# A change to a kernel

A Trainium2 kernel in raw Bass. Each change is traced through the code before it is run; then its result is given, and at the end why.

## The inputs

From the reference program:

~~~python
kernel_name = 'mk_early_fusion_d1_tok_img768_r4_623f56'
~~~

The reference program's inputs, by name, type and shape:

~~~text
x: float32 [32, 3, 112, 112]
txt: float32 [32, 32, 192]
L0_tok_pl_w: float32 [192, 3, 16, 16]
L0_tok_pl_b: float32 [192]
L0_tok_pl_dw: float32 [192, 1, 3, 3]
L0_tok_pl_pw: float32 [192, 192, 1, 1]
L0_tok_pl_pwb: float32 [192]
L0_tok_pg_w1: float32 [192, 768, 1, 1]
L0_tok_pg_b1: float32 [192]
L0_tok_pg_dw: float32 [192, 1, 3, 3]
L0_tok_pg_pw: float32 [192, 192, 1, 1]
L0_tok_pg_pwb: float32 [192]
L0_tok_pg_w2: float32 [192, 192, 1, 1]
L0_tok_pg_b2: float32 [192]
L0_tok_alpha: float32 [1, 192, 1, 1]
L0_tok_f1_dw: float32 [192, 1, 3, 3]
L0_tok_f1_pw: float32 [192, 192, 1, 1]
L0_tok_f1_pwb: float32 [192]
L0_tok_f2_dw: float32 [192, 1, 3, 3]
L0_tok_f2_pw: float32 [192, 192, 1, 1]
L0_tok_f2_pwb: float32 [192]
L0_tok_f3_dw: float32 [192, 1, 3, 3]
L0_tok_f3_pw: float32 [192, 192, 1, 1]
L0_tok_f3_pwb: float32 [192]
L0_tok_ln_g: float32 [192]
L0_tok_ln_b: float32 [192]
L0_tok_cls: float32 [1, 1, 192]
L0_attn_w_norm1: float32 [192]
L0_attn_W_in: float32 [384, 192]
L0_attn_W_gate: float32 [384, 192]
L0_attn_W_xproj: float32 [128, 384]
L0_attn_W_dt: float32 [384, 96]
L0_attn_b_dt: float32 [384]
L0_attn_A_log: float32 [384, 16]
L0_attn_D_skip: float32 [384]
L0_attn_W_out: float32 [192, 384]
L0_attn_w_ffn_norm: float32 [192]
L0_attn_W_up: float32 [512, 192]
L0_attn_W_gate_ffn: float32 [512, 192]
L0_attn_W_down: float32 [192, 512]
L0_ffn_ln1_g: float32 [192]
L0_ffn_ln1_b: float32 [192]
L0_ffn_in_proj_w: float32 [576, 192]
L0_ffn_in_proj_b: float32 [576]
L0_ffn_out_proj_w: float32 [192, 192]
L0_ffn_out_proj_b: float32 [192]
L0_ffn_ln2_g: float32 [192]
L0_ffn_ln2_b: float32 [192]
L0_ffn_router_w: float32 [8, 192]
L0_ffn_router_b: float32 [8]
L0_ffn_w1: float32 [8, 192, 768]
L0_ffn_b1: float32 [8, 768]
L0_ffn_w2: float32 [8, 768, 192]
L0_ffn_b2: float32 [8, 192]
~~~

## The kernel

This version passes the check below. Parts that the changes do not touch are left out, as marked.

~~~python
import itertools
from contextlib import ExitStack
import numpy as np
import concourse.bass as bass
from concourse import mybir
F32 = mybir.dt.float32
BF16 = mybir.dt.bfloat16
I32 = mybir.dt.int32
ALU = mybir.AluOpType
ACT = mybir.ActivationFunctionType
AX = mybir.AxisListType
B = 32
D = 192
HD = D // 2
# ... lines 15 to 17 left out
S = 1 + PATCHES + TXT
# ... lines 19 to 22 left out
class Own:
    def __init__(self, eng, sem, base=0):
        self.eng, self.sem, self.base, self.n = eng, sem, base, 0
# ... lines 26 to 29 left out
    def need(self, n):
        self.eng.wait_ge(self.sem, self.base + n)
class Stage:
    pass
def stack(base, *tensors):
    at = {}
    for name, size in tensors:
        at[name] = base
        base += -(-size // 32) * 32
    return at, base
# ... lines 40 to 63 left out
V_N = 129
CH = 4
IM = B // CH
NP = IM * PATCHES
# ... lines 68 to 78 left out
def tokenizer(nc, ctx, at, ps, H, vec, ident, eye, xcol, w_pl, w_pg, had, pw_mix, w96, vecs, pwb_row, lng_row, lnb_row, cls_row, txt):
    if True:
        def sb(name, shape, dt=F32):
            return nc.alloc_sbuf_tensor_at(name, shape, dt, offset=at[name])
        sems = []
        def sem(name):
            sems.append(ctx.enter_context(nc.semaphore(name)))
            return sems[-1]
# ... lines 87 to 98 left out
        L2 = sb("L2", [HD, 2, CH, NP])
# ... lines 100 to 104 left out
        TWO, PAIRS = ROW * GRID + PATCHES, IM // 2
        T0 = P1[0:TWO].rearrange("p k n -> p (k n)")[:, 0:CH * PAIRS * D].rearrange("p (b c) -> p b c", b=CH * PAIRS)
        rows = sb("rows", [TWO, 3, D])
# ... lines 108 to 144 left out
        def dw(eng, own, src, dst, tiles, c, col, done, given=None, read=None, tap=tap, parts=TAP_PARTS):
            part = src.shape[0]
            for k in tiles:
                if given is not None:
                    eng.wait_ge(*given(k))
                for t in range(9):
                    if t == 8 and read is not None:
                        eng.wait_ge(*read(k))
                    w = vec[0:part, col + 9 * k + t:col + 9 * k + t + 1]
                    for a, b in parts:
                        cols = slice(a * GRID, b * GRID)
                        acc = flat(psF[0:part, cols])
# ... lines 157 to 160 left out
                        else:
                            i = eng.scalar_tensor_tensor(flat(dst[:, k, cols]) if t == 8 else acc, tap(src, k, c, t, a, b), w, acc,
# ... lines 163 to 165 left out
            eng.sem_inc(done, 1)
# ... lines 167 to 195 left out
        def tensor(pe, tail):
# ... lines 197 to 233 left out
            for w in range(WAVES):
# ... lines 235 to 279 left out
                if w == WAVES - 2:
                    pe.wait_ge(s_r1, CH)
                    tail("first gates")
# ... lines 283 to 298 left out
        def scalar(act, tail):
# ... lines 300 to 303 left out
            for k, row in enumerate((pwb_row, lng_row, lnb_row)):
                act.dma_start(rows[:, k, :], row.rearrange("(a c) -> a c", a=1).broadcast_to([TWO, D])).then_inc(s_rows, 16)
# ... lines 306 to 347 left out
            for w in range(WAVES):
# ... lines 349 to 363 left out
                if w < CH:
# ... lines 365 to 368 left out
                    for k in range(2):
                        act.activation(L2[:, k, w, :], psA[0:HD, k, 0:NP], ACT.Identity,
# ... lines 371 to 403 left out
                if w == WAVES - 2:
                    tail("first gates")
                if w == CH - 2:
                    diagonals()
        def vector(v, tail):
# ... lines 409 to 416 left out
            def take_rows(c):
                for n in range(c * FILLS, (c + 1) * FILLS):
                    v.wait_ge(s_f[2], n + 1)
                    v.tensor_tensor(T0[:, 2 * n:2 * n + 2, :], f3_bank[n % 2].rearrange("p (j c) -> p j c", j=2),
                                    rows[:, 0:1, :].broadcast_to([TWO, 2, D]), ALU.add).then_inc(s_t0, 1)
# ... lines 422 to 428 left out
                for b in range(c * PAIRS, (c + 1) * PAIRS):
                    i = own.did(v.scalar_tensor_tensor(T0[:, b, :], T0[:, b, :], mv[:, b, 0:1], rows[:, 1, :], ALU.subtract, ALU.mult))
                own.need(i)
            def norm_rows(c):
                v.wait_ge(s_rs, c + 1)
                for b in range(c * PAIRS, (c + 1) * PAIRS):
                    i = v.scalar_tensor_tensor(T0[:, b, :], T0[:, b, :], rs[:, b:b + 1], rows[:, 2, :], ALU.mult, ALU.add)
# ... lines 436 to 473 left out
            tail("last rows")
            norm_rows(CH - 1)
        def gpsimd(g, tail):
            own = Own(g, s_ownp)
            def roots(c):
                g.wait_ge(s_mv, (c + 1) * PAIRS)
                a = slice(c * PAIRS, (c + 1) * PAIRS)
# ... lines 481 to 498 left out
            for w in range(WAVES):
# ... lines 500 to 514 left out
                if 0 <= w - 2 < CH:
                    c = w - 2
                    g.wait_ge(s_r2, c + 1)
                    for k in range(2):
                        i = g.tensor_tensor(by_images(PF[2], k, c), L2[:, k, c, :].rearrange("p (r i c) -> p r i c", i=IM, r=GRID),
# ... lines 520 to 528 left out
G = 4
N = G * S
ROUNDS = B // G
INNER = 384
NI = INNER // 128
STATE = 16
FFN = 512
NF = FFN // 128
EXPERTS = 8
TILES = B * S * 2 // 128 + EXPERTS - 1
RW = 208
CAP = -(-B * S // 128) * 128
BUCKET_ROWS = EXPERTS * CAP + 8 * 128
def at_least(eng, sem, value):
    if not isinstance(value, int) or value > 0:
        eng.wait_ge(sem, value)
HEADS = 12
DH = 16
DFF = 768
KF = DFF // 128
# ... lines 549 to 551 left out
def attention_front(nc, ctx, at, ps, H, vec, ident, w_qk, w_v, w_ao, w_r, rows_c, cst):
    def sb(name, shape, dt=F32):
        return nc.alloc_sbuf_tensor_at(name, shape, dt, offset=at[name])
    def sem(name):
        return ctx.enter_context(nc.semaphore(name))
# ... lines 557 to 560 left out
    kB = sb("kB", [128, 2, 3, G, 4, S]); V = sb("V", [S, 2, G, HEADS, DH + 1]); XS = sb("XS", [S, 2, G, RW]); inc = sb("c_inc", [S, EXPERTS, G + 1])
# ... lines 562 to 568 left out
    def loads(sp):
        for dst, src in ((wqk, w_qk), (wv, w_v), (wao, w_ao), (wr, w_r), (cs, cst)):
            sp.dma_start(dst[:], src).then_inc(s_w, 16)
        sp.dma_start(bro[:], rows_c.rearrange("(a n) -> a n", a=1).broadcast_to([S, 2 * D + EXPERTS])).then_inc(s_w, 16)
# ... lines 573 to 604 left out
    def project(pe, name, m_, done):
        for k in range(2):
            mm = pe.matmul(ps[:, BANKS[name], 0:N], wqk[:, k, m_, :], x2T[:, k, :], start=k == 0, stop=k == 1)
        mm.then_inc(done, 1)
# ... lines 609 to 628 left out
    def keep_keys(act, j, par, m_, place):
        act.wait_ge(s_k, j * 3 + (m_ + 1))
        for h in range(4):
            c = slice(32 * h, 32 * h + 32)
# ... lines 633 to 652 left out
def mamba(nc, ctx, block, at, ps, tok, fr, H, vec, ident, w_zg, w_x, w_dt, a_log, w_o, w_ug, w_dn, bc_d, xs):
    if True:
        def sb(name, shape, dt=F32):
            return nc.alloc_sbuf_tensor_at(name, shape, dt, offset=at[name])
        def sem(name):
            return ctx.enter_context(nc.semaphore(name))
        mv = sb("b_mv", [S, B, 2]); root = sb("b_root", [S, 2, B]); nb = sb("b_nb", [S, 2, B]); negm = sb("b_negm", [S, B])
        st = sb("b_st", [S, IM, 6]); r1, r12, nb1, nb12 = root[:, 0, :], root[:, 1, :], nb[:, 0, :], nb[:, 1, :]
        wzg = sb("wzg", [128, 3, INNER]); wx = sb("wx", [128, NI, 128]); wdt = sb("wdt", [HD, INNER])
        wo = sb("wo", [128, NI, D]); wug = sb("wug", [128, 3, FFN]); wdn = sb("wdn", [128, NF, D])
        A = sb("A", [128, NI, STATE])
        zero = sb("b_zero", [128, RW])
        s_w = sem("b_w"); s_wA = sem("b_wA"); s_wo = sem("b_wo"); s_wug = sem("b_wug"); s_cst = sem("b_cst"); s_zero = sem("b_zs"); s_zf = sem("b_zf")
# ... lines 666 to 671 stand in the diff
        sg = sb("sg", [128, 2, N]); z = sb("z", [128, 2, NI * N]); dtin = sb("dtin", [HD, N])
# ... lines 673 to 679 stand in the diff
        ss = sb("b_ss", [S, G]); ms = sb("b_ms", [S, G]); rr = sb("b_rr", [S, G])
        SIDE, SIDE0, BANK_A, BANK_S, BANK_Y = 2, 6, 0, 2, 4
        HALF = NI * N // 2
        s_A = sem("b_A"); s_A2 = sem("b_A2"); s_r1 = sem("b_r1s")
        s_hn = sem("b_hn"); s_tr = sem("b_tr"); s_hT = sem("b_hT"); s_gt = sem("b_gt"); s_zi = sem("b_zi")
        s_sg = sem("b_sg"); s_z = sem("b_z"); s_xp = sem("b_xp"); s_dtin = sem("b_dtin")
# ... lines 686 to 692 stand in the diff
        hs = ps[:, BANK_S:BANK_S + 2, :].rearrange("p a b -> p (a b)")[:, 0:NI * N]
        PIECES = ((0, 0, 0, N), (0, 1, N, HALF), (1, 1, HALF, 2 * N), (1, 2, 2 * N, 3 * N))
        def f2(t):
            return t.rearrange("p a b -> p (a b)")
        SIDE_TILES = [("O0", 0, s_x1, 2, 1), ("O1", 0, s_x1, 2, 2), ("RT0", 1, s_hT, 2, 1), ("RT1", 1, s_hT, 2, 2),
                      ("RG0", 1, s_z, 3, 1), ("RI0", 1, s_z, 3, 1), ("RG1", 1, s_z, 3, 2), ("RI1", 1, s_z, 3, 2),
                      ("RG2", 1, s_z, 3, 3), ("RI2", 1, s_z, 3, 3), ("X", 1, s_dtin, 1, 1),
                      ("PT0", 0, s_hfT, 2, 1), ("PT1", 0, s_hfT, 2, 2), ("D0", 1, s_xd, 3, 1), ("D1", 1, s_xd, 3, 2),
                      ("D2", 1, s_xd, 3, 3), ("G0", 0, s_av, 4, 1), ("U0", 0, s_av, 4, 1),
                      ("G1", 0, s_av, 4, 2), ("U1", 0, s_av, 4, 2), ("G2", 0, s_av, 4, 3), ("U2", 0, s_av, 4, 3),
# ... lines 703 to 707 left out
        WIDE.update(N0=BANK_Y, N1=BANK_Y + 1)
# ... lines 709 to 712 left out
        def program(engine, scan_first, step, pre, post, ending, side_first=False, done=(), late=lambda: None):
# ... lines 714 to 722 left out
            for s in range(STATE):
                if s not in done:
# ... lines 725 to 728 left out
            late()
# ... lines 730 to 735 left out
                turn(last, 1, s, True, True, False)
            ending(last)
        @block.sync
        def _(sp):
            def tail(point):
                if point == "stages over":
                    for dst, src in ((wzg, w_zg), (wx, w_x), (wdt, w_dt)):
                        sp.dma_start(dst[:], src).then_inc(s_w, 16)
                if point == "last sums":
# ... lines 745 to 750 stand in the diff
                sp.wait_ge(s_BCs, j + 1)
                if j >= 2:
                    sp.wait_ge(s_bx, (j - 1) * STATE)
# ... lines 754 to 763 stand in the diff
                    sp.wait_ge(s_zero, 1)
# ... lines 765 to 777 stand in the diff
            def free(name, mine, other):
                n = PLACE[name]
                side = SIDE_TILES[n][1]
                for back in range(1, len(SIDE_TILES) // SIDE + 1):
                    k = n - SIDE * back
                    _, kind, s_free, per, at = SIDE_TILES[k]
                    index = mine if kind == side else other
                    if index is None:
                        continue
                    if k < 0:
# ... lines 788 to 791 left out
            def turn(src, names, done, mine, other):
                for k in range(2):
# ... lines 794 to 796 left out
                    mm.then_inc(done, 1)
            def pair(banks, w, x, m, done):
                c_ = slice(m * 128, (m + 1) * 128)
                for k in range(2):
                    pe.matmul(ps[:, banks[k], 0:N], w[:, k, c_], x[:, 0, :], start=True, stop=False)
                for k in range(2):
                    half = slice(64 * k, 64 * k + 64)
                    pe.matmul(ps[:, banks[k], 0:N], w[half, 2, c_], x[half, 1, :], start=False, stop=True).then_inc(done[k], 1)
            def step_size(name, m, j, other):
                free(name, j, other)
                pe.matmul(ps[:, bank(name), 0:N], wdt[:, m * 128:(m + 1) * 128], dtin[:], start=True, stop=True).then_inc(s_dtp, 1)
            def pre(j, par, s, other):
                if s == 2:
                    pe.wait_ge(s_hn, j + 1)
                    turn(hn, ("RT0", "RT1"), s_tr, j, other)
                if s in (3, 4, 5):
# ... lines 813 to 817 left out
                    pair((bank(f"RG{m}"), bank(f"RI{m}")), wzg, hT, m, (s_gt, s_zi))
                if s == 6:
                    pe.wait_ge(s_z, j * 3 + 3)
                    free("X", j, other)
                    for k in range(NI):
                        mm = pe.matmul(ps[:, bank("X"), 0:N], wx[:, k, :], z[:, par, k * N:(k + 1) * N],
                                       start=k == 0, stop=k == NI - 1)
# ... lines 825 to 831 left out
            def post(p, par, s, other):
                if s == 1:
                    pe.wait_ge(s_y, p + 1)
                    for h in range(2):
                        free(f"O{h}", p, other)
                        for q in range(2):
                            c = (2 * h + q) * S
                            for k in range(NI):
                                mm = pe.matmul(ps[0:S, bank(f"O{h}"), q * D:(q + 1) * D], y[:, k * N + c:k * N + c + S], wo[:, k, :],
                                               start=k == 0, stop=k == NI - 1)
# ... lines 842 to 859 left out
                        if not is_last(p):
                            free(f"N{h}", p, other)
                        for q in range(2):
                            c = (2 * h + q) * S
                            for k in range(NF):
                                mm = pe.matmul(ps[0:S, wide(f"N{h}", p), q * D:(q + 1) * D], av[:, k, c:c + S], wdn[:, k, :],
                                               start=k == 0, stop=k == NF - 1)
                        mm.then_inc(s_dn, 1)
            def first():
                pe.wait_ge(tok.s_t0, CH * IM // 4)
                pe.sem_inc(s_left, 1)
                pe.wait_ge(s_cst, 2)
            def add_y(i, par, s):
                pe.wait_ge(s_hc, i * STATE + (s + 1))
                if s == 0:
                    at_least(pe, s_y, i)
                if s == STATE - 1:
                    if isinstance(i, int) and i == 0:
                        pe.wait_ge(s_skip, 1)
                    for h, m, a, b in PIECES:
                        pe.matmul(ps[:, BANK_Y + h, a - h * HALF:b - h * HALF], skip[:, m, :], z[:, par, a:b], start=False, stop=False)
                for h in range(2):
                    mm = pe.matmul(ps[:, BANK_Y + h, 0:HALF], ident[:], f2(hc[:, s % LONG])[:, h * HALF:(h + 1) * HALF],
                                   start=s == 0, stop=s == STATE - 1)
                mm.then_inc(s_ys, 1)
            def step(i, par, s, last):
                add_y(i, par, s)
            def late():
                pe.wait_ge(s_wo, 32)
                pe.wait_ge(s_wug, 16)
            EARLY = (2, 3, 4)
            def tail(point):
                for s in {"first gates": (2, 3), "second gates": (4,)}[point]:
                    pre(0, 0, s, None)
# ... lines 894 to 918 left out
            program(pe, first, step, pre, post, ending, side_first=True, done=EARLY, late=late)
        @block.scalar
        def _(act):
            def keep_turned(dst, names, v_, done, kept, j):
                high = slice(64, 128)
                act.wait_ge(done, j * 2 + 1)
                act.activation(dst[:, 0, :], ps[:, bank(names[0]), 0:N], ACT.Identity, bias=0.0, scale=vec[:, v_:v_ + 1]).then_inc(kept, 1)
                act.wait_ge(done, j * 2 + 2)
                for rows in (high, slice(0, 64)):
                    a = act.activation(dst[rows, 1, :], ps[high, bank(names[1]), 0:N], ACT.Identity, bias=0.0, scale=vec[high, v_ + 1:v_ + 2])
# ... lines 929 to 932 left out
            def softplus_in(j, m):
                act.wait_ge(s_dtp, j * 3 + (m + 1))
                act.activation(rl[:, m, :], ps[:, bank(f"D{m}"), 0:N], ACT.Relu, bias=vec[:, V_B_DT + m:V_B_DT + m + 1])
                act.activation(ax[:, m, :], ps[:, bank(f"D{m}"), 0:N], ACT.Abs, bias=vec[:, V_B_DT + m:V_B_DT + m + 1]).then_inc(s_xd, 1)
            def logarithm(j):
                act.wait_ge(s_u, j + 1)
                act.activation(f2(lnw[:]), f2(u[:]), ACT.Ln, bias=1.0).then_inc(s_c1, 1)
            def pre(j, par, s, other):
                if s == 1:
                    if isinstance(j, int) and j == 0:
                        act.wait_ge(s_r1, 1)
                    for q in range(G):
                        h_, b = rows_of(j, q)
                        a = act.activation(hn[:, q, :], h_, ACT.Identity, bias=nb12[:, b], scale=r12[:, b])
                    a.then_inc(s_hn, 1)
                if s == 2:
                    keep_turned(hT, ("RT0", "RT1"), V_H_NORM, s_tr, s_hT, j)
                if s in (3, 4, 5):
# ... lines 951 to 954 left out
                    act.activation(sg[:, m % 2, :], ps[:, bank(f"RG{m}"), 0:N], ACT.Tanh, scale=0.5).then_inc(s_sg, 1)
                if s == 6:
                    act.wait_ge(s_xp, j + 1)
                    at_least(act, s_bd, j * 16)
                    act.activation(BCs[:], ps[96:96 + 2 * STATE, bank("X"), 0:N], ACT.Copy).then_inc(s_BCs, 1)
                    act.activation(dtin[:], ps[0:HD, bank("X"), 0:N], ACT.Copy).then_inc(s_dtin, 1)
# ... lines 961 to 963 left out
                if s == 9:
                    softplus_in(j, 2)
                    act.wait_ge(s_xd, j * 3 + 3)
                    act.activation(f2(u[:]), f2(ax[:]), ACT.Exp, scale=-1.0).then_inc(s_u, 1)
# ... lines 968 to 997 left out
            def decays(i, par, t):
                for h, parts in ((0, ((0, 0, G, 0), (1, 0, G // 2, N))), (1, ((1, G // 2, G, 0), (2, 0, G, N // 2)))):
                    at_least(act, s_scan, 2 * (i * STATE + t) + (h - 1))
# ... lines 1001 to 1007 left out
                    a.then_inc(s_ab, 1)
            def first():
# ... lines 1010 to 1018 left out
            def drain(p):
                act.wait_ge(s_ys, p * STATE + STATE)
                act.activation(y[:].rearrange("p (a n) -> p a n", a=2), ps[:, BANK_Y:BANK_Y + 2, 0:HALF], ACT.Copy).then_inc(s_y, 1)
            def step(i, par, s, last):
# ... lines 1023 to 1026 left out
                if s == 3 and isinstance(i, int) and i == 0:
                    act.wait_ge(s_bx, 1)
                    for m in range(NI):
                        a = act.activation(skip[:, m, :], ident[:], ACT.Copy, scale=vec[:, V_DSKIP + m:V_DSKIP + m + 1])
                    a.then_inc(s_skip, 1)
            def late():
                act.wait_ge(s_r1, CH)
            def tail(point):
                for s in {"first gates": (1, 2, 3), "second gates": (4,)}[point]:
# ... lines 1036 to 1054 left out
            program(act, first, step, pre, post, ending, side_first=True, done=(1, 2, 3, 4), late=late)
        @block.vector
        def _(v):
# ... lines 1058 to 1060 left out
            def chunk_stats(c):
                a = slice(c * IM, (c + 1) * IM)
# ... lines 1063 to 1074 left out
            def pre(j, par, s, other):
                if s in (3, 4, 5):
# ... lines 1077 to 1079 left out
                    v.scalar_tensor_tensor(z[:, par, m * N:(m + 1) * N], sg[:, m % 2, :], 1.0, ps[:, bank(f"RI{m}"), 0:N],
                                           ALU.add, ALU.mult).then_inc(s_z, 1)
                if s == 10 and isinstance(j, int) and j == 0:
                    v.wait_ge(s_u, 1)
                    v.tensor_scalar(f2(ax[:]), f2(u[:]), 1.0, -1.0, ALU.add, ALU.add).then_inc(s_w1, 1)
                    v.wait_ge(s_w1, 1)
                    v.tensor_tensor(f2(ax[:]), f2(u[:]), f2(ax[:]), ALU.subtract).then_inc(s_sp, 1)
                    v.wait_ge(s_sp, 1)
                    v.tensor_tensor(f2(ax[:]), f2(ax[:]), f2(rl[:]), ALU.add).then_inc(s_sp, 1)
# ... lines 1089 to 1091 left out
                    v.tensor_tensor(f2(dt[:, par]), f2(ax[:]), f2(lnw[:]), ALU.add).then_inc(s_dt, 1)
# ... lines 1093 to 1107 left out
                    v.scalar_tensor_tensor(av[:, m, :], th[:, m % 2, :], 0.5, ps[:, wide(f"U{m}", p), 0:N], ALU.mult, ALU.mult).then_inc(s_av, 1)
                if s in (14, 15):
                    h = s - 14
                    if h == 0:
                        v.wait_ge(s_add, p + 1)
                    v.wait_ge(s_dn, p * 2 + (h + 1))
                    v.tensor_tensor(H[:, bass.ds(p * G + 2 * h, 2), :], x1[:, 2 * h:2 * h + 2, :],
                                    ps[0:S, wide(f"N{h}", p), 0:2 * D].rearrange("p (j c) -> p j c", j=2), ALU.add).then_inc(s_H, 1)
            def scan(i, t):
                for h in range(2):
# ... lines 1118 to 1124 stand in the diff
            def first():
                v.sem_inc(s_left, 1)
                scan(0, 0)
# ... lines 1128 to 1136 stand in the diff
                if point == "last but one taps":
                    v.wait_ge(tok.s_cls, 32)
                    chunk_stats(0)
                    v.wait_ge(s_w, 48)
                    v.tensor_scalar(wzg[:, 1, :], wzg[:, 1, :], 0.5, None, ALU.mult)
                    v.tensor_scalar(wzg[64:128, 2, :], wzg[64:128, 2, :], 0.5, None, ALU.mult).then_inc(s_cst, 1)
                if point == "last wave":
                    v.wait_ge(tok.s_lr, CH - 1)
                    pre(0, 0, 3, None)
                if point == "last taps":
                    pre(0, 0, 4, None)
                if point == "last rows":
# ... lines 1149 to 1180 left out
            program(v, first, step, pre, post, ending, done=(3, 4, 5, 6))
        @block.gpsimd
        def _(g):
            def chunk_roots(c):
                a = slice(c * IM, (c + 1) * IM)
# ... lines 1186 to 1188 left out
                g.tensor_tensor(nb[:, :, a], root[:, :, a], negm[:, a].rearrange("p (a b) -> p a b", a=1).broadcast_to([S, 2, IM]),
                                ALU.mult).then_inc(s_r1, 1)
            def pre(j, par, s, other):
                if s in (10, 11) and isinstance(j, int) and j == 0:
                    return
                if s == 10:
                    g.tensor_scalar(f2(ax[:]), f2(u[:]), 1.0, -1.0, ALU.add, ALU.add).then_inc(s_w1, 1)
                    g.wait_ge(s_w1, j + 1)
                    g.tensor_tensor(f2(ax[:]), f2(u[:]), f2(ax[:]), ALU.subtract).then_inc(s_sp, 1)
                    g.wait_ge(s_sp, j * 2 + 1)
                    g.tensor_tensor(f2(ax[:]), f2(ax[:]), f2(rl[:]), ALU.add).then_inc(s_sp, 1)
                if s == 11:
                    g.wait_ge(s_c1, j + 1)
                    g.wait_ge(s_sp, j * 2 + 2)
                    g.tensor_tensor(f2(dt[:, par]), f2(ax[:]), f2(lnw[:]), ALU.add).then_inc(s_dt, 1)
                    g.wait_ge(s_dt, j + 1)
                    g.tensor_tensor(f2(dtz[:, par]), f2(dt[:, par]), z[:, par, :], ALU.mult).then_inc(s_dtz, 1)
            def post(p, par, s, other):
                if s == 4:
                    g.wait_ge(s_ms, p + 1)
                    g.tensor_tensor(rr[:], ms[:], nh[:, 0, 0:G], ALU.pow).then_inc(s_rr, 1)
                if s == 6:
                    g.wait_ge(s_hf, p + 1)
                    for k in range(2):
                        n = g.tensor_tensor(x1[:, 2 * k:2 * k + 2, :], x1[:, 2 * k:2 * k + 2, :],
                                            H[:, bass.ds(p * G + 2 * k, 2), :], ALU.add)
# ... lines 1215 to 1221 stand in the diff
                p = (par + t // STATE) % 2
                g.tensor_tensor(Bx[:, t % RING], dtz[:, p],
                                BC[:, t % STATE // GROUP, 0, t % GROUP, :].rearrange("p (a n) -> p a n", a=1).broadcast_to([128, NI, N]),
                                ALU.mult).then_inc(s_bx, 1)
            def first():
                g.wait_ge(tok.s_tapped, CH)
                g.wait_ge(tok.s_dwf[2], CH)
                g.sem_inc(s_left, 1)
                for t in range(AHEAD):
# ... lines 1231 to 1233 left out
                    g.wait_ge(s_u, i + 2)
                if not last or s + AHEAD < STATE:
                    inputs(i, par, s + AHEAD)
            def tail(point):
                chunk_roots(0)
            g.memset(nh[:], -0.5).then_inc(s_nh, 1)
            g.wait_ge(s_nh, 1)
            tok.gpsimd(g, tail)
            for c in range(1, CH):
                chunk_roots(c)
            g.memset(zero[:], 0.0).then_inc(s_zero, 1)
            def ending(last):
                g.wait_ge(s_bx, ROUNDS * STATE)
                fr.fills(g, lambda: g.wait_ge(s_hc, ROUNDS * STATE))
                fr.roots(g, 0)
                post(last, 1, 4, None)
                post(last, 1, 6, None)
                fr.roots(g, 1)
                fr.roots(g, 2)
            program(g, first, step, pre, post, ending)
        left = Stage()
        left.s_H, left.s_add = s_H, s_add
        return left
K_NORM, K_PICK, K_RANK, K_GATES, K_PLACE = 8, 7, 13, 6, 4
FIRST = 12
HANDED = 7
FULL_ROUNDS = 4
assert (FULL_ROUNDS * G * S * 2 - EXPERTS * 127) // 128 >= FIRST
def attention(nc, ctx, block, at, ps, fr, left, H, out, xs, W1, W2, te, to, ident, vec, w1d, w2d, b1d, b2d):
    if True:
        def sb(name, shape, dt=F32):
            return nc.alloc_sbuf_tensor_at(name, shape, dt, offset=at[name])
        def sem(name):
            return ctx.enter_context(nc.semaphore(name))
# ... lines 1268 to 1284 left out
        le_rest = sb("c_le2", [1, TILES + 1 - FIRST, EXPERTS]); XS_more = [sb("XS3", [S, G, RW]), sb("XS2", [S, G, RW])]
# ... lines 1286 to 1299 left out
        ex = experts(nc, ctx, at, ps, out, W1, W2, te, to, ident, vec, xs, s_s, s_tab, s_b2)
# ... lines 1301 to 1330 left out
        def _(sp):
# ... lines 1332 to 1342 left out
            sp.dma_start(ex.b2[:], b2d.rearrange("(a e) d -> a e d", a=1).broadcast_to([128, EXPERTS, D])).then_inc(s_b2, 16)
# ... lines 1344 to 1356 left out
            for done in s_late:
                sp.wait_ge(done, 16 * 2 * G)
# ... lines 1359 to 1362 left out
        def _(pe):
# ... lines 1364 to 1375 left out
            def turn(src, names, done, i):
                for k in range(2):
# ... lines 1378 to 1381 left out
                    mm.then_inc(done, 1)
            def project(name, m_, done, j):
# ... lines 1384 to 1386 left out
                mm.then_inc(done, 1)
# ... lines 1388 to 1428 left out
            def step(i, par, q):
                g = i * G + q
                if behind(i, q, 0):
# ... lines 1432 to 1434 left out
                    at_least(pe, s_E, g)
# ... lines 1436 to 1443 left out
                if behind(i, q, 2):
# ... lines 1445 to 1450 left out
                    at_least(pe, s_x3, i * G + (q - 3))
# ... lines 1452 to 1570 left out
        def _(v):
# ... lines 1572 to 1577 left out
            def step(i, par, q):
                if behind(i, q, 0):
# ... lines 1580 to 1583 left out
                    at_least(v, s_pt, i * G + (q - 1))
                    for a in range(2):
                        n = v.tensor_tensor(E[:, q % 2, 6 * a:6 * a + 6, :], sc[:, a],
                                            mx[:, q % 2, 6 * a:6 * a + 6].rearrange("p (h a) -> p h a", a=1).broadcast_to([S, 6, S]),
                                            ALU.subtract)
                    n.then_inc(s_E, 1)
                if behind(i, q, 2):
# ... lines 1591 to 1595 left out
                    v.tensor_tensor(ao[:, c % 2], o[:, :, 0:DH], rc[:, c % 2].rearrange("p (h a) -> p h a", a=1).broadcast_to([S, HEADS, DH]),
# ... lines 1597 to 1609 left out
                if behind(i, q, 3):
# ... lines 1611 to 1613 left out
                    if c == 0:
                        at_least(v, s_add, r - 1)
# ... lines 1616 to 1638 left out
            def norm(p, par, q):
                if q == 3:
# ... lines 1641 to 1651 left out
                    assert n == K_NORM, n
            ie = iota_e.rearrange("p (a e) -> p a e", a=1).broadcast_to(W)
            def col(a):
                return a.rearrange("p (b a) -> p b a", a=1).broadcast_to(W)
# ... lines 1656 to 1666 left out
            def pick(p):
# ... lines 1668 to 1671 left out
                v.tensor_tensor(L[:], ps[0:S, bank("LG"), 0:G * EXPERTS].rearrange("p (b e) -> p b e", b=G),
                                bro[:, 2 * D:].rearrange("p (a e) -> p a e", a=1).broadcast_to(W), ALU.add).then_inc(s_L, 1)
# ... lines 1674 to 1682 left out
                assert own.n == K_PICK, own.n
            def rank(p):
# ... lines 1685 to 1697 left out
                assert own.n == K_RANK - K_GATES, own.n
            def gates(p):
# ... lines 1700 to 1709 left out
                assert own.n == K_GATES, own.n
            def offsets(p):
# ... lines 1712 to 1714 left out
                v.tensor_tensor(sl[:], ps[0:S, bank("PX"), 0:G * EXPERTS].rearrange("p (e q) -> p q e", q=G),
                                first_row.rearrange("p (a e) -> p a e", a=1).broadcast_to(W), ALU.add).then_inc(s_sl, 1)
            def place(p):
# ... lines 1718 to 1725 left out
                assert n == K_PLACE, n
# ... lines 1727 to 1734 left out
            def which_experts(first, number, le):
                TW = [1, number, EXPERTS]
                do(v.tensor_tensor(le[:], ct[:].rearrange("p (a e) -> p a e", a=1).broadcast_to(TW),
                                   iota_t[0:1, 0:number].rearrange("p (t a) -> p t a", a=1).broadcast_to(TW), ALU.is_le))
                do(v.tensor_reduce(tf[:, 0:number], le[:], AX.X, ALU.add))
                own.did(v.tensor_scalar(te[:, first:first + number], tf[:, 0:number], float(EXPERTS - 1), None, ALU.min))
                do(v.tensor_tensor(le[:], le[:], hop[:].rearrange("p (a e) -> p a e", a=1).broadcast_to(TW), ALU.mult))
            def which_rows(first, number, le, starts):
# ... lines 1743 to 1746 left out
                do(v.tensor_copy(to[:, first:first + number], tf[:, 0:number]))
# ... lines 1748 to 1802 left out
        def _(g):
            g.wait_ge(s_w, 16 * 6)
            g.wait_ge(s_r1, 3)
            def scatter(p, c, ks=(0, 1)):
                for k in ks:
                    g.indirect_dma_start(out=xs, out_offset=bass.IndirectOffsetOnAxis(ap=slot[:, p % 2, k, c:c + 1], axis=0),
# ... lines 1809 to 1861 left out
            t.done()
def experts(nc, ctx, at, ps, out, W1, W2, te, to, ident, vec, xs, s_s, s_tab, s_b2):
    if True:
        def sb(name, shape, dt=F32):
            return nc.alloc_sbuf_tensor_at(name, shape, dt, offset=at[name])
        def sem(name):
            return ctx.enter_context(nc.semaphore(name))
        xg = sb("xg", [128, 2, RW]); xT = sb("xT", [128, 2, 2, 128]); b1 = sb("e_b1", [128, KF, EXPERTS]); wh = sb("wh", [128, 4, DFF // 2]); hb = sb("hb", [128, 2, DFF])
        hT = sb("hT_", [128, 2, KF, 128]); yb = sb("yb", [128, 2, D]); yt = sb("yt", [128, 4, D]); b2 = sb("b2", [128, EXPERTS, D])
# ... lines 1871 to 1874 left out
        s_ht = sem("e_ht"); s_hT = sem("e_hT"); s_y = sem("e_y"); s_yb = sem("e_yb"); s_yt = sem("e_yt"); s_add = sem("e_add")
# ... lines 1876 to 1879 left out
        def rest_of(engine, step, first):
            for j in range(first, FIRST + 4):
# ... lines 1882 to 1891 left out
        def loads(sp):
            t = Stage()
            def load(j, p):
                row = sp.value_load(to[0:1, bass.ds(j, 1)] if not isinstance(j, int) else to[0:1, j:j + 1],
                                    min_val=0, max_val=BUCKET_ROWS - 128)
                sp.dma_start(xg[:, p, :], xs[bass.ds(row, 128), :]).then_inc(s_xg[p], 16)
# ... lines 1898 to 1909 left out
        def tensor(pe):
# ... lines 1911 to 1914 left out
            def turn(j, p):
                pe.wait_ge(s_xg[p], per_slot(j, p))
                if not isinstance(j, int) or j >= 3:
                    at_least(pe, s_xT, j)
# ... lines 1919 to 1921 left out
            def up(j, p4, e):
# ... lines 1923 to 1925 left out
                at_least(pe, s_ge, j)
# ... lines 1927 to 1929 left out
                for h in range(2):
                    half = slice(64 * h, 64 * h + 64)
# ... lines 1932 to 1934 left out
            def flip(j, p):
                pe.wait_ge(s_ge, j + 1)
                at_least(pe, s_hT, j)
# ... lines 1938 to 1940 left out
            def down(j, p, e, between):
                pe.wait_ge(s_hT, j + 1)
                at_least(pe, s_yb, j)
                for k in range(KF):
                    if k == 1:
                        between()
                    mm = pe.matmul(ps[:, Y, 0:D], hT[:, p, k, :], W2[:, k, bass.ds(e, 1), :].rearrange("p a n -> p (a n)"),
                                   start=k == 0, stop=k == KF - 1)
                mm.then_inc(s_y, 1)
# ... lines 1950 to 1967 left out
        def scalar(act):
            t = Stage()
            def affine(j, p):
                act.wait_ge(s_tx, j + 1)
                high = slice(64, 128)
                act.activation(xT[:, p, 0, :], ps[:, turned(j), 0:128], ACT.Identity, bias=vec[:, V_E_B:V_E_B + 1], scale=vec[:, V_E_G:V_E_G + 1])
                for rows in (high, slice(0, 64)):
                    a = act.activation(xT[rows, p, 1, :], ps[high, turned(j), 128:256], ACT.Identity,
# ... lines 1976 to 1983 left out
            def hidden(j, p):
# ... lines 1985 to 1991 left out
                for k in range(KF):
                    a = act.activation(hT[:, p, k, :], ps[:, FLIPPED + k // 3, (k % 3) * 128:(k % 3 + 1) * 128], ACT.Gelu,
# ... lines 1994 to 2006 left out
        def vector(v):
# ... lines 2008 to 2018 left out
            def affine(j, p):
                v.wait_ge(s_tx, j + 1)
                high = slice(64, 128)
                v.tensor_scalar(xT[:, p, 0, :], ps[:, turned(j), 0:128], vec[:, V_E_G:V_E_G + 1], vec[:, V_E_B:V_E_B + 1], ALU.mult, ALU.add)
                for rows in (high, slice(0, 64)):
                    a = v.tensor_scalar(xT[rows, p, 1, :], ps[high, turned(j), 128:256], vec[high, V_E_G + 1:V_E_G + 2],
                                        vec[high, V_E_B + 1:V_E_B + 2], ALU.mult, ALU.add)
                a.then_inc(s_xT, 1)
            def step(j, p4):
# ... lines 2028 to 2040 left out
                if is_tile(j - 1):
                    n = (p4 + 3) % 4
                    v.wait_ge(s_y, j)
# ... lines 2044 to 2055 left out
        def gpsimd(g):
# ... lines 2057 to 2064 left out
            def done():
# ... lines 2066 to 2069 left out
            t.add, t.done, t.high_rows = add, done, high_rows
# ... lines 2071 to 2080 left out
def _two_thirds(a):
    import numpy as np
    a = np.asarray(a).reshape(192)
    return np.stack([a[0:128], np.concatenate([a[128:192], a[128:192]])], axis=1)
def _paired(first, second):
    import numpy as np
    first, second = np.asarray(first).T, np.asarray(second).T
    return np.stack([first[0:128], second[0:128], np.concatenate([first[128:192], second[128:192]])], axis=1)
def _mixed(loc, g):
    import numpy as np
    loc, g = np.asarray(loc).reshape(192, -1), np.asarray(g).reshape(192, -1)
    return np.stack([loc[0:128], np.concatenate([loc[128:192], g[128:192]]), g[0:128]], axis=1)
# ... lines 2093 to 2108 left out
def _layout(x):
# ... lines 2110 to 2118 left out
    a["w96"] = np.stack([t[n].reshape(192, 192).T.reshape(2, 96, 192)
# ... lines 2120 to 2130 left out
    a["cls_row"] = np.broadcast_to(t["tok_cls"].reshape(1, 192), (32, 192))
    a["txt"] = t["txt"]
    rows = lambda w, p: w.T.reshape(-1, p, w.shape[0]).transpose(1, 0, 2)
    a["w_zg"] = _paired(t["attn_W_gate"], t["attn_W_in"])
    wx = t["attn_W_xproj"]
    a["w_x"] = rows(wx, 128)
    a["w_dt"] = t["attn_W_dt"].T
    a["a_log"] = t["attn_A_log"].reshape(3, 128, 16).transpose(1, 0, 2)
    a["w_o"] = rows(t["attn_W_out"], 128)
    a["w_ug"] = _paired(t["attn_W_gate_ffn"], t["attn_W_up"])
    a["w_dn"] = rows(t["attn_W_down"], 128)
    a["eye"] = np.eye(128, dtype=f32)
    wq, wk, wv = t["ffn_in_proj_w"].reshape(3, 192, 192)
    a["w_qk"] = rows(np.concatenate([_heads(wq), _heads(wk)]), 96).reshape(96, 2, 6, 128)
    a["w_v"], a["w_ao"], a["w_r"] = rows(wv, 96), rows(t["ffn_out_proj_w"], 96), rows(t["ffn_router_w"], 96)
# ... lines 2146 to 2152 left out
    before = np.triu(np.ones((s, s), f32), 1)
    keep = np.ones((8, 5), f32)
    keep[:, 0] = 0
    wide = lambda v: np.broadcast_to(v.reshape(1, -1), (s, v.size))
    token = 128 + np.arange(32)[None, :] * s + np.arange(s)[:, None]
    a["cst"] = np.concatenate([before, np.ones((s, s), f32), wide(np.arange(8, dtype=f32)), wide(np.arange(8, dtype=f32) * CAP),
                               wide(keep), token.astype(f32), wide(np.arange(49, dtype=f32))], axis=1)
    return {k: np.ascontiguousarray(v) for k, v in a.items()}
def places(base):
    F, NS = 4, 3 * N * 4
    shared, base = stack(-(-base // 32) * 32, ("vec", V_N * F), ("b_id", 128 * F), ("te", (TILES + 1) * F),
                         ("to", (TILES + 1) * F))
    pad, half = PADN * F, NP * 2 * F
    dense = 2 * IM * ROW * GRID * F
    early, over = stack(base, ("wp", 6 * D * F), ("hd", 2 * PIX * F), ("wc", KT * 2 * D * F), ("pwm", 3 * D * F), ("xc", 2 * KT * NP * F),
                        ("D1", 3 * NP * F), ("LS", half), ("G2", half), ("TG", half), ("PF0", 2 * pad), ("PF1", 2 * pad))
# ... lines 2169 to 2181 stand in the diff
    rest, top = stack(late["prod"], ("dt", 2 * NS), ("dtz", 2 * NS), ("xl", 2 * G * D * F))
    assert top <= late["DF0"]
    states, top = stack(top, ("hc", 4 * NS))
    assert top <= late["rows"]
    post, top = stack(top, ("y", NS), ("x1", G * D * F), ("hf", G * D * F), ("hfT", 2 * N * F), ("th", 2 * N * F), ("av", NF * N * F),
                      ("wug", 4 * FFN * F), ("b_zero", RW * F), ("b_ss", G * F), ("b_ms", G * F), ("b_rr", G * F))
    assert top <= end
    stats, _ = stack(end, ("b_st", IM * 6 * F), ("b_mv", B * 2 * F), ("b_root", 2 * B * F), ("b_nb", 2 * B * F), ("b_negm", B * F),
                     ("b_nh", 2 * IM * F))
    small = G * F
    table = G * EXPERTS * F
    front, top = stack(base, ("wqk", 12 * 128 * F), ("wv", 2 * D * F), ("wao", 2 * D * F), ("wr", 2 * EXPERTS * F),
                       ("bro", (2 * D + EXPERTS) * F), ("c_cst", (2 * S + 2 * EXPERTS + EXPERTS * (G + 1) + B + TILES + 1) * F), ("qb", 3 * F),
                       ("c_turned", G * D * F), ("x2T", 2 * N * F), ("qT", 2 * NS), ("V", 2 * G * HEADS * (DH + 1) * F),
                       ("c_mv", 2 * B * F), ("c_root", 2 * B * F), ("c_stats", 6 * B * F), ("c_nh", 2 * B * F))
    assert top <= first["BC"]
    routing, top = stack(top, ("c_x", 2 * D * F), ("ao", 2 * D * F), ("aoT", 4 * S * F), ("XN", 2 * G * D * F),
                         *((name, table) for name in ("c_L", "c_eq", "c_t", "c_l2", "c_sel0", "c_sel1", "c_gt0", "c_gt1", "c_sl")),
                         *((name, small) for name in ("c_ms", "c_rr", "c_m0", "c_m1", "c_it", "c_d", "c_e2", "c_gs0", "c_gs1")),
                         ("c_st", G * 6 * F), ("c_mg", G * 2 * F), ("c_sf", 2 * G * F), ("c_slot", 4 * G * F), ("c_ni", EXPERTS * F),
                         ("c_nt", EXPERTS * F), ("c_ct", EXPERTS * F), ("c_hop", EXPERTS * F), ("c_tf", (TILES + 1) * F),
# ... lines 2203 to 2209 stand in the diff
                       ("tail", 4 * (EXPERTS + 1) * F), ("dest", 4 * F))
    assert top <= heads["kB"] + 12 * N * F
    tiles2, top = stack(heads["kB"] + 12 * N * F, ("hb", 2 * DFF * F), ("hT_", 2 * KF * 128 * F), ("XS2", G * RW * F))
    assert top <= heads["XS"]
    table_, top = stack(front["wqk"], ("XS3", G * RW * F), ("c_le2", (TILES + 1 - FIRST) * EXPERTS * F))
    assert top <= front["wv"]
    table1, top = stack(front["c_stats"], ("c_le1", FIRST * EXPERTS * F), ("c_fl", EXPERTS * F), ("c_t1", EXPERTS * F))
    assert top <= front["c_nh"]
    at = {}
    for part in (shared, early, late, first, scan, more, rest, states, post, stats, front, routing, heads, heads2, w_experts, tiles, tiles2, table_, table1):
        at.update(part)
    return at
def program(nc, io):
    xs = nc.dram_tensor("buckets", (BUCKET_ROWS, RW), F32, kind="Internal").ap()
    bc_d = nc.dram_tensor("bc_rows", (2, 2 * STATE, N), F32, kind="Internal").ap()
    with nc.sbuf_tensor("H", [S, B, D], F32) as H:
        with ExitStack() as ctx, ExitStack() as tok_ctx:
# ... lines 2227 to 2234 left out
            left = mamba(nc, ctx, block, at, ps, tok, fr, H, vec, ident, io["w_zg"], io["w_x"], io["w_dt"], io["a_log"], io["w_o"],
                         io["w_ug"], io["w_dn"], bc_d, xs)
# ... lines 2237 to 2241 left out
            attention(nc, ctx, block, at, ps, fr, left, H, io["out"], xs, W1, W2, te, to, ident, vec, io["w1d"], io["w2d"], io["b1d"], io["b2d"])
# ... lines 2243 to 2253 left out
~~~

## The check

Each version is built for the chip and then run in the instruction-level simulator with its race detector on. The run must end, and the outputs must be finite and agree with the reference within bounds. A version can fail by a data race, a semaphore race, a deadlock, NaN or inf, wrong values, a read of memory that it has not written, or a refusal by the build. The simulator fills memory that was never written with NaN and refuses most reads of bytes that still belong to an earlier tile. The race detector takes semaphore waits and drains, with what follows from them, as order. Queue order serves between TensorE's matmuls and transposes, except in the row-tile case below; on another engine it does not order a compute instruction's write after an earlier compute instruction's read, whatever the distance. It also counts as data races, when nothing orders them, two engines on one PSUM bank and 32-partition quadrant, reads included; two matmuls from different row tiles of one tiling mode into one bank and quadrant; and two Pool instructions in which different Q7 cores both read or both write the same 16 partitions, the cores being counted from each operand's start partition. A wait on an engine's compute instruction covers its earlier compute instructions. Most reads of SBUF or PSUM bytes last written under another tensor's name are refused, padding included.

## Change 1, to the kernel above

~~~diff
--- before.py
+++ after.py
@@ -666,6 +666,7 @@
         s_own = sem("b_own"); s_left = sem("b_left"); s_var = sem("b_var"); s_root = sem("b_roots"); s_nh = sem("b_nhs"); nh = sb("b_nh", [S, 2, IM])
         RING = 4
         GROUP = 4
+        PARTS = (1, 1, 2, 2)
         LONG = 4
         AHEAD = 3
         xl = sb("xl", [S, 2, G, D]); hn = sb("hn", [S, G, D]); hT = sb("hT", [128, 2, N])
@@ -673,7 +674,7 @@
         BCs = sb("BCs", [2 * STATE, N])
         rl = sb("rl", [128, NI, N]); ax = sb("ax", [128, NI, N]); u = sb("u", [128, NI, N]); lnw = sb("lnw", [128, NI, N])
         dt = sb("dt", [128, 2, NI, N]); dtz = sb("dtz", [128, 2, NI, N])
-        BC = sb("BC", [128, STATE // GROUP, 2, GROUP, N]); Bx = sb("Bx", [128, RING, NI, N])
+        BC = sb("BC", [128, STATE // GROUP, 2, GROUP, N]); CL = sb("CL", [128, GROUP, N]); Bx = sb("Bx", [128, RING, NI, N])
         hc = sb("hc", [128, LONG, NI, N]); skip = sb("skip", [128, NI, 128])
         y = sb("y", [128, NI * N]); x1 = sb("x1", [S, G, D]); hf = sb("hf", [S, G, D]); hfT = sb("hfT", [128, 2, N])
         th = sb("th", [128, 2, N]); av = sb("av", [128, NF, N])
@@ -686,7 +687,7 @@
         s_BCs = sem("b_BCs"); s_bd = sem("b_bd"); s_BC = [sem(f"b_BC{g}") for g in range(STATE // GROUP)]
         s_dtp = sem("b_dtp"); s_xd = sem("b_xd"); s_u = sem("b_u")
         s_w1 = sem("b_w1"); s_c1 = sem("b_c1"); s_sp = sem("b_sp"); s_dt = sem("b_dt"); s_dtz = sem("b_dtz")
-        s_ab = sem("b_ab"); s_bx = sem("b_bx"); s_scan = sem("b_scan"); s_hc = sem("b_hc"); s_ys = sem("b_ys"); s_skip = sem("b_skip"); s_y = sem("b_y")
+        s_ab = sem("b_ab"); s_bx = sem("b_bx"); s_scan = sem("b_scan"); s_hc = sem("b_hc"); s_hm = sem("b_hm"); s_ys = sem("b_ys"); s_skip = sem("b_skip"); s_y = sem("b_y")
         s_o = sem("b_o"); s_x1 = sem("b_x1"); s_sq = sem("b_sqs"); s_ms = sem("b_mss"); s_rr = sem("b_rr2"); s_hf = sem("b_hf"); s_tr2 = sem("b_tr2")
         s_hfT = sem("b_hfT"); s_g = sem("b_g"); s_up = sem("b_up"); s_th = sem("b_th"); s_tv = sem("b_tv"); s_av = sem("b_av"); s_dn = sem("b_dn")
         s_H = sem("b_H"); s_xl = sem("b_xl"); s_add = sem("b_add")
@@ -745,6 +746,10 @@
                     sp.dma_start(A[:], a_log).then_inc(s_wA, 16)
                     for dst, src in ((wo, w_o), (wdn, w_dn)):
                         sp.dma_start(dst[:], src).then_inc(s_wo, 16)
+            def fill(j):
+                part = BUCKET_ROWS // ROUNDS
+                sp.dma_start(xs[j * part:(j + 1) * part, :].rearrange("(n p) c -> p n c", p=128),
+                             zero[:].rearrange("p (a c) -> p a c", a=1).broadcast_to([128, part // 128, RW])).then_inc(s_zf, 16)
             tok.sync(sp, tail)
             for j in range(ROUNDS):
                 par = j % 2
@@ -754,10 +759,31 @@
                 sp.dma_start(bc_d[par], BCs[:]).then_inc(s_bd, 16)
                 sp.wait_ge(s_bd, 16 * (j + 1))
                 rows = bc_d[par].rearrange("(a k g s) n -> a g k s n", a=1, k=2, s=GROUP)
-                for g in range(STATE // GROUP):
-                    if j >= 1:
-                        sp.wait_ge(s_hc, (j - 1) * STATE + (g + 1) * GROUP)
-                    sp.dma_start(BC[:, g], rows[:, g].broadcast_to([128, 2, GROUP, N])).then_inc(s_BC[g], 16)
+                def spread(g, k=slice(0, 2)):
+                    dst = BC[:, g, k]
+                    if k == slice(1, 2) and g == 3 and par == 1:
+                        dst = CL[:].rearrange("p (k s) n -> p k s n", k=1)
+                    sp.dma_start(dst, rows[:, g, k].broadcast_to([128, k.stop - k.start, GROUP, N])).then_inc(s_BC[g], 16)
+                old = (j - 1) * STATE
+                if j >= 1:
+                    sp.wait_ge(s_hc, old + 4)
+                spread(0)
+                if j >= 2:
+                    sp.wait_ge(s_hc, old)
+                spread(3, slice(1, 2))
+                if j >= 1:
+                    fill(j)
+                    sp.wait_ge(s_hc, old + 8)
+                spread(1)
+                if j >= 1:
+                    sp.wait_ge(s_bx, old + 12)
+                spread(2, slice(0, 1))
+                if j >= 1:
+                    sp.wait_ge(s_bx, old + 16)
+                spread(3, slice(0, 1))
+                if j >= 1:
+                    sp.wait_ge(s_hc, old + 12)
+                spread(2, slice(1, 2))
                 if j == 0:
                     sp.wait_ge(tok.s_out[CH - 1], 32)
                     sp.dma_start(wug[:], w_ug).then_inc(s_wug, 16)
@@ -765,13 +791,11 @@
                     sp.wait_ge(s_left, 4)
                     for s_ in tok.sems:
                         sp.sem_clear(s_)
-                part = BUCKET_ROWS // ROUNDS
-                sp.dma_start(xs[j * part:(j + 1) * part, :].rearrange("(n p) c -> p n c", p=128),
-                             zero[:].rearrange("p (a c) -> p a c", a=1).broadcast_to([128, part // 128, RW])).then_inc(s_zf, 16)
+                    fill(0)
             sp.wait_ge(s_dt, ROUNDS)
             fr.loads(sp)
             for g in range(STATE // GROUP):
-                sp.wait_ge(s_BC[g], 16 * ROUNDS)
+                sp.wait_ge(s_BC[g], 16 * PARTS[g] * ROUNDS)
             sp.wait_ge(s_zf, 16 * ROUNDS)
         @block.tensor
         def _(pe):
@@ -1118,7 +1142,7 @@
                     v.wait_ge(s_ab, 2 * (i * STATE + t) + (h + 1))
                     if h == 0:
                         v.wait_ge(s_bx, i * STATE + (t + 1))
-                        at_least(v, s_hc, i * STATE + t)
+                    at_least(v, s_hc if h else s_hm, i * STATE + t)
                     c = slice(h * HALF, (h + 1) * HALF)
                     v.tensor_tensor_scan(hs[:, c], ps[:, BANK_A + h, 0:HALF], f2(Bx[:, t % RING])[:, c],
                                          0.0, ALU.mult, ALU.add).then_inc(s_scan, 1)
@@ -1128,9 +1152,10 @@
             def step(i, par, s, last):
                 v.wait_ge(s_scan, 2 * (i * STATE + s) + 2)
                 at_least(v, s_ys, i * STATE + (s - LONG + 1))
-                v.tensor_tensor(hc[:, s % LONG], hs.rearrange("p (a n) -> p a n", a=NI),
-                                BC[:, s // GROUP, 1, s % GROUP, :].rearrange("p (a n) -> p a n", a=1).broadcast_to([128, NI, N]),
-                                ALU.mult).then_inc(s_hc, 1)
+                C = CL[:, s % GROUP, :] if par == 1 and s // GROUP == 3 else BC[:, s // GROUP, 1, s % GROUP, :]
+                for a, b, done in ((0, 2, s_hm), (2, 3, s_hc)):
+                    v.tensor_tensor(hc[:, s % LONG, a:b], hs.rearrange("p (a n) -> p a n", a=NI)[:, a:b],
+                                    C.rearrange("p (a n) -> p a n", a=1).broadcast_to([128, b - a, N]), ALU.mult).then_inc(done, 1)
                 if not last or s + 1 < STATE:
                     scan(i, s + 1)
             def tail(point):
@@ -1215,7 +1240,7 @@
                     n.then_inc(s_add, 1)
             def inputs(i, par, t):
                 if t % GROUP == 0:
-                    g.wait_ge(s_BC[t % STATE // GROUP], (i + t // STATE + 1) * 16)
+                    g.wait_ge(s_BC[t % STATE // GROUP], (i + t // STATE + 1) * 16 * PARTS[t % STATE // GROUP])
                 at_least(g, s_scan, 2 * (i * STATE + (t - RING + 1)))
                 if t % STATE == 0:
                     g.wait_ge(s_dtz, i + t // STATE + 1)
@@ -2169,13 +2194,13 @@
     late, end = stack(over, ("PF2", 2 * pad), ("L2", CH * half), ("R2", half), ("prod", PRODUCTS * NP * F), ("DF0", dense),
                       ("DF1", dense), ("DF2", dense), ("wf", 8 * D * F), ("rows", 3 * D * F), ("gate", 8 * F), ("st", IM * 6 * F),
                       ("mv", B * 2 * F), ("ve", B * F), ("rs", B * F), ("nh", B * F), ("P1", 3 * pad))
-    first, top = stack(base, ("rl", NS), ("ax", NS), ("u", NS), ("lnw", NS), ("hn", G * D * F), ("hT", 2 * N * F), ("sg", 2 * N * F), ("skip", NI * 128 * F),
-                       ("dtin", N * F), ("BCs", N * F), ("room", N * F + 4096), ("wzg", 4 * INNER * F), ("wx", NI * 128 * F + 544), ("wdt", INNER * F),
+    first, top = stack(base, ("rl", NS), ("ax", NS), ("u", NS), ("lnw", NS), ("hn", G * D * F), ("hT", 2 * N * F), ("sg", 2 * N * F),
+                       ("dtin", N * F), ("BCs", N * F), ("skip", NI * 128 * F), ("wzg", 4 * INNER * F), ("wx", NI * 128 * F + 544), ("wdt", INNER * F),
                        ("BC", 2 * STATE * N * F))
     first["diag"] = -(-first["dtin"] // 64) * 64
     assert early["xc"] <= first["diag"] and first["diag"] + 9 * HD * F <= first["wzg"] and first["wzg"] <= early["D1"]
     assert top <= late["L2"] and first["BC"] < early["PF0"]
-    scan, top = stack(top, ("Bx", 4 * NS))
+    scan, top = stack(top, ("Bx", 4 * NS), ("CL", 4 * N * F))
     assert top <= late["L2"]
     more, top = stack(late["L2"], ("z", 2 * NS), ("A", NI * STATE * F), ("wo", NI * D * F), ("wdn", NF * D * F))
     assert top <= late["prod"]
@@ -2203,7 +2228,7 @@
                          ("mx", 2 * HEADS * F), ("rc", 2 * HEADS * F), ("Mx", EXPERTS * (G + 1) * F))
     top = max(top, first["BC"])
     heads, top = stack(top, ("c_inc", EXPERTS * (G + 1) * F), ("kB", 24 * N * F), ("XS", 2 * G * RW * F))
-    assert top <= scan["Bx"]
+    assert top <= late["L2"]
     heads2, top = stack(top, ("E", 2 * HEADS * S * F), ("PT", 2 * HEADS * S * F))
     w_experts, end = stack(top, ("W1", EXPERTS * W1_ROW * F), ("wh", 2 * DFF * F), ("W2", KF * EXPERTS * D * F))
     tiles, top = stack(heads["kB"], ("xg", 2 * RW * F), ("xT", 4 * 128 * F), ("e_b1", KF * EXPERTS * F), ("yb", 2 * D * F), ("yt", 4 * D * F), ("b2", EXPERTS * D * F),
~~~

### Trace

1. The hunks, in order.
 - `PARTS = (1, 1, 2, 2)` is new: DMAs per group per round.
 - `CL` is a new SBUF tensor [128, 4, N], and `s_hm` a new semaphore.
 - `fill(j)` is factored out. The SP loop replaces one DMA per group by `spread` calls: groups 0 and 1 whole, groups 2 and 3 as separate B and C halves, with group 3's C half in `CL` on odd rounds. The order is 0, 3C, fill, 1, 2B, 3B, 2C.
 - `fill(0)` moves after the `s_left` block, and the final waits use `PARTS`.
 - `scan` waits `s_hm` for h=0 and `s_hc` for h=1.
 - `step` splits the `hc` product into m 0:2 (`s_hm`) and 2:3 (`s_hc`).
 - `inputs` scales its `s_BC` wait by `PARTS`.
 - Layout: `skip` moves behind `BCs`, `room` goes, `CL` follows `Bx`, and the `heads` assertion is relaxed to `late["L2"]`.

2. Split product against the scans. Let `N` be the round's columns, with NI = 3, so HALF = 1.5N. The first product reads `hs` columns 0 to 2N, the second 2N to 3N. The next scan h=0 overwrites 0 to 1.5N and waits `at_least(v, s_hm, i*STATE + t)`. At t=1, i=0 that is 1, given by step 0's first product. Scan h=1 overwrites 1.5N to 3N and waits `s_hc` 1, given by the second product, whose completion covers the first. At t=0, i=0 both values are 0 and no wait is made. At i=7, t=15 both are 127, and steps 0 to 126 have given 127 of each. Closed.

3. `hc` towards PE. `add_y` waits `s_hc` at i*STATE+s+1. The `s_hc` increment sits on the second Vector product, so both parts are covered. The rewrite of ring slot s%4 still waits `s_ys`. Operands keep matching shapes [128, b-a, N]; `hs` is the only PSUM input, and C is in SBUF. Closed.

4. Overwrites of BC and CL. Take j=3: old = 32.
 - Group 0 waits `s_hc` 36, so round 2's steps 0 to 3 are over, and with them the Bx inputs that the scans needed.
 - 3C goes to `CL` after `s_hc` 32, so round 1, the last user of `CL`, is over.
 - 2B waits `s_bx` 44, 3B waits `s_bx` 48, and 2C waits `s_hc` 44.
 - For j=2, 3C goes to `BC[:, 3, 1]`, last read in round 0; `s_hc` ≥ 20 and then 16 cover it, and round 1 reads `CL`.

 No byte is overwritten early. `step` picks `CL` with par == 1 and s//4 == 3, which matches `par == 1` and `g == 3` in `spread`. The `k == slice(1, 2)` comparison is a plain Python one and holds.

5. Does the C read have its data? Vector has no wait on `s_BC`; it relies on `s_bx`, which follows the Pool wait for the whole group. For group 3 in round i, t=12, that is `g.wait_ge(s_BC[3], (i + 1) * 16 * 2)`: 32 in round 0, 64 in round 1. If 32 really meant that 3C(0) and 3B(0) had both landed, C would be safe. The question is which increments can meet 32.

6. Increments on `s_BC[3]`: 3C(0) +16, 3B(0) +16, 3C(1) +16, 3B(1) +16, and so on. Can 3C(1) be in flight while 3B(0) is? SP's waits from 3B(0) to 3C(1) are:
 - `tok.s_out`;
 - `s_left` 4;
 - `s_BCs` 2;
 - `s_bd` 32;
 - `s_hc` old+4 = 4, since old = 0.

 None is a wait on `s_BC[3]`. An indirect one through Pool would need Pool to have passed its t=12 wait. Pool issues `inputs(i, par, s + AHEAD)` with AHEAD = 3, so t=12 comes at step 9. `s_hc` 4 needs only steps 0 to 3. `s_BCs` 2 comes from the Scalar `pre` with s == 6 for round 1, which waits `s_xp` and `s_bd`; the X matmul waits `s_z` from pre slots 3 to 5. Those slots ask for nothing at step 9 or later. `s_left` is incremented in each engine's `first`, and on Pool before its first input.

7. So 3C(1) may be issued before Pool has passed 32. The Trainium skill's DMA page ("Why a DMA increments its semaphore by 16 and not by 1") says that two DMAs in flight on one semaphore can let a wait pass early, because the later one's engine completions fill the count; being on one queue does not order completions. Here 16 from 3C(0), part of 3B(0) and part of 3C(1) could make 32 only if 3C(1) were in flight before 3B(0) had landed. If so, Pool would read `BC[:, 3, 0]` before every share of it has landed.

8. Is it repeated in a middle trip? For round 3 the wait is 128. 3C(4) is issued once `s_hc` ≥ 52 (old = 48), `s_BCs` 5 and `s_bd` 80 hold, and `s_bx` ≥ 48 covers inputs of rounds 0 to 2 only. 3B(3) is again not confirmed by a wait on `s_BC[3]`. In the last round nothing follows, so 256 is exact. The pattern of no wait on `s_BC[3]` therefore holds for rounds 0 to 6.

9. What did the removed wait give? The old loop waited `s_hc` at (j-1)*16+16 before group 3's next DMA. That implied Pool had used all four group-3 inputs and so passed its `s_BC[3]` wait. The new 3C replaces this with a wait one round weaker. For group 2, 2B(j) waits `s_bx` old+12, which lies past Pool's group-2 wait at t=8, and 2C follows; that group closes. Groups 0 and 1 close by `s_hc` old+4 and old+8. Within one round, 3C and 3B share the semaphore harmlessly, since the full 32 is asked.

10. Layout. `CL` is first written at j=1, after `s_left` 4, so the tokenizer's users are past. Its addition is four N-rows against the removed `room` of N*F+4096, with the assertion `top <= late["L2"]` kept. `heads` may now run into `Bx`; `fr.fills` has an `s_hc` 128 wait, but its body is left out. `skip` now lies further up, where the front's `V` also goes, and PE reads `skip` at the last step after the same `s_hc` 128. Whether Pool fills part of `V` there is in left-out lines, so it stays a secondary doubt about a data race. `skip` over `diag` is written only at step 3, after PE has passed the gates and X matmuls that follow the tokenizer.

11. `fill` uses `zero`. Its wait `s_zero` 1 stands at the top part of the loop for round 0, and `fill(0)` comes after it; `s_zf` totals 16*8. The final `s_BC` waits of 128, 128, 256, 256 match the issued DMAs. Closed.

12. Weighing: the likely finding is on `s_BC[3]`. Pool's wait for 32 in round 0 may be met by increments of 3C(1) in place of 3B(0)'s, if nothing orders the two. It would be met in the first round, well before any doubt about `V` and `skip` at the end. The expected report is a semaphore race, since the count itself would be ambiguous; the stale read of BC would be its consequence.

Verdict before the run: it fails with a semaphore race (chance of passing: 12 in 100).

### Result

The version failed with a data race.

~~~text
RaceCondition: Single-core race (core 0)
READ(skip_129) without proper synchronization with prior op WRITE(V_91) which is Pool instruction #292, but this READ is only synchronized with Pool instructions through #290.
Prior Instruction I-6096 :  PL Memset out=[dt.float32@V_91_set:[[1632, 82], [1, 1632]]] mode=Const constant=1065353216  update:S[c_cst]++1
Current Instruction I-1398 :  PE Matmult wait:S[b_hc]>=128 out=[dt.float32@ps_set+2048:[[4096, 128], [1, 328]]] in=[dt.float32@z_116_set+984:[[1968, 128], [1, 328]], dt.float32@skip_129_set:[[384, 128], [1, 128]]] start_tensor_calc=False stop_tensor_calc=False tile_size=(128, 128) tile_position=(0, 0) 
~~~

## Trying a fix

Step 10's doubt is the fault: Pool #292 fills `V_91` while PE reads `skip_129`, ordered only through #290. `skip` must return beneath `qT`, its former neighbour. For steps 6 and 7, a full-count wait shows the previous group-3 increments landed before 3C(j).

~~~diff
--- before.py
+++ after.py
@@ -771,4 +771,5 @@
                 if j >= 2:
                     sp.wait_ge(s_hc, old)
+                at_least(sp, s_BC[3], 16 * PARTS[3] * j)
                 spread(3, slice(1, 2))
                 if j >= 1:
@@ -2196,7 +2197,7 @@
                       ("mv", B * 2 * F), ("ve", B * F), ("rs", B * F), ("nh", B * F), ("P1", 3 * pad))
     first, top = stack(base, ("rl", NS), ("ax", NS), ("u", NS), ("lnw", NS), ("hn", G * D * F), ("hT", 2 * N * F), ("sg", 2 * N * F),
-                       ("dtin", N * F), ("BCs", N * F), ("skip", NI * 128 * F), ("wzg", 4 * INNER * F), ("wx", NI * 128 * F + 544), ("wdt", INNER * F),
+                       ("skip", NI * 128 * F), ("dtin", N * F), ("BCs", N * F), ("wzg", 4 * INNER * F), ("wx", NI * 128 * F + 544), ("wdt", INNER * F),
                        ("BC", 2 * STATE * N * F))
-    first["diag"] = -(-first["dtin"] // 64) * 64
+    first["diag"] = -(-first["skip"] // 64) * 64
     assert early["xc"] <= first["diag"] and first["diag"] + 9 * HD * F <= first["wzg"] and first["wzg"] <= early["D1"]
     assert top <= late["L2"] and first["BC"] < early["PF0"]
~~~

From `base`, `skip` takes bytes 24064 to 25600, below `V` at 25664, as before the change. `diag` keeps its failing-version address, and `wzg` stays at 28224, so the space total is unchanged. The added wait counts only DMAs already issued, so it cannot deadlock. What remains is a hidden race where `XS`, `E`, `PT` or `W1` now meets `Bx` or `CL`; their left-out orderings likely cover it. Chance of passing: 77 in 100.

The patched version passed the check.

The run confirms that the patched layout passes and that no hidden race around `XS`, `Bx` or `CL` is reported; it was not run on a chip. Moving `skip` cures the reported fault and keeps the split and `CL`. `qT` is not a neighbour of `skip` but a later tenant of its bytes: it takes 17792 to 25664 from `base`, so `skip` lies wholly inside it. What orders the writers of `qT` after PE's reads of `skip` stands in left-out lines, so that order rests on the passing runs before the change and after the patch. No run tested the group-3 wait alone. A Pool wait for `s_ys` 128 in `ending`, before `fr.fills`, is another place for the mend.

## Why change 1 failed

The check's rule decides: a wait on an engine's compute instruction covers it and its earlier compute instructions, not later ones. `s_hc` is Vector's count, and PE's last reads of `skip` come only after its own wait for `s_hc` 128, so that count does not tell Pool that PE has done them. Before the change `skip` ended at 25600, and `V` began at 25664. On a chip the ones could replace `skip` coefficients before PE reads them, since engines synchronise only by semaphores (the Trainium skill's overview).

The trace in hindsight. Step 10 reached the place, naming `skip`, `V` and the shared `s_hc` 128, but left it a "secondary doubt". It never formed the byte sums, nor asked which wait holds a writer of `V` until PE has read. The `first` and `front` stacks give the overlap, and `fr.fills(g, lambda: g.wait_ge(s_hc, ROUNDS * STATE))` shows no wait on PE. The width `DH + 1` of `V` suggests a column to fill; the message shows that the Memset writes all 1632 elements of each row of `V`.

Some smaller statements were wrong without bearing on the result. Step 1 says that `fill(0)` moves after the `s_left` block, but the old loop's round 0 fill already came after it. Step 11 puts the `s_zero` wait at the top part of the loop; it stands after the `wug` DMA and before the `s_left` wait, still ahead of `fill(0)`. Step 6's list of waits therefore lacks `s_zero` 1, which Pool gives before its first input, so it does not show Pool past its t=12 wait.

Steps 6, 7 and 12 ranked `s_BC[3]` first, but the failing run reported the data race instead. An increment that is ordered neither after the wait nor after the increments it counted can race. The patched version adds a full-count wait on `s_BC[3]`; a chip run was not made.

To carry over. When a layout change moves a buffer, add up the offsets against every later stage that reuses those bytes. Then check that each new tenant's writer is ordered after the last reader's completion, by that reader's own count or by anything that follows it. The increment that merely lets that reader start is not enough.
